# A change to a kernel

A Trainium2 kernel in raw Bass. Each change is traced through the code before it is run; then its result is given, and at the end why.

## The inputs

From the reference program:

~~~python
kernel_name = 'mk_adaln_ffn_d4_seqx_r8_746b77'
~~~

The reference program's inputs, by name, type and shape:

~~~text
x: float32 [64, 32, 512]
itok_B_8_3872: int32 [64]
itok_B_1_14: int32 [64]
itok_B_0_7: int32 [64]
itok_B_9_3973: int32 [64]
L0_cond_log_dt: float32 [32]
L0_cond_C: float32 [32, 64, 2]
L0_cond_log_A_real: float32 [32, 64]
L0_cond_A_imag: float32 [32, 64]
L0_cond_D: float32 [32]
L0_ffn_weight_fp8: float8_e4m3fn [512, 512]
L0_ffn_weight_scale: float32 [1]
L1_cond_weight: float32 [16, 512, 512]
L1_ffn_w1: float32 [1376, 512]
L1_ffn_w2: float32 [1376, 512]
L1_ffn_w3: float32 [512, 1376]
L2_cond_W: float32 [512, 512]
L2_cond_Wr: float32 [8, 512]
L2_cond_A: float32 [8, 16, 512]
L2_cond_B: float32 [8, 512, 16]
L2_ffn_Wq: float32 [64, 512]
L2_ffn_Wr: float32 [48, 64]
L2_ffn_aux_keys: float32 [128, 64]
L2_ffn_aux_values: float32 [128, 512]
L2_ffn_Wvd: float32 [32, 512]
L2_ffn_Wvu: float32 [512, 32]
L2_ffn_Wu1: float32 [128, 512]
L2_ffn_bu1: float32 [128]
L2_ffn_Wu2: float32 [1, 128]
L2_ffn_bu2: float32 [1]
L2_ffn_gate_w1: float32 []
L2_ffn_gate_bias: float32 []
L2_ffn_log_rel: float32 [128]
L3_cond_conv_w: float32 [1, 1, 5]
L3_ffn_W: float32 [512, 512]
L3_ffn_b: float32 [512]
L3_ffn_A: float32 [512, 32]
L3_ffn_Bmat: float32 [32, 512]
L3_ffn_LiMEs: float32 [8, 32]
~~~

## The kernel

This version passes the check below. Parts that the changes do not touch are left out, as marked.

~~~python
import numpy as np
import concourse.bass as bass
from concourse import mybir
from contextlib import ExitStack
f32 = mybir.dt.float32
f16 = mybir.dt.float16
bf16 = mybir.dt.bfloat16
i32 = mybir.dt.int32
u8 = mybir.dt.uint8
u16 = mybir.dt.uint16
ALU = mybir.AluOpType
ACT = mybir.ActivationFunctionType
AX = mybir.AxisListType
P = 128
NB, S, D = 64, 32, 512
TOK = NB * S
DC = D // P
TB = 4
TW = TOK // TB
# ... lines 20 to 25 left out
GH = 2
HG = S // GH
ADAPT = 16
GB = 4
GX = 3
GA = 3
NGR = (NB + ADAPT * (GB - 1)) // GB
# ... lines 33 to 39 left out
HALF = 1408
SENT = 6
CMULT = LC + LA
# ... lines 43 to 50 left out
ROUND = float(1.5 * 2 ** 23)
# ... lines 52 to 59 left out
C_MUL = C_ID + P
C_IOTA = C_MUL + CMULT
# ... lines 62 to 64 left out
C_COLS = C_BND + len(BOUNDS)
# ... lines 66 to 76 left out
def build(nc, A, out):
    ctx = ExitStack()
    with ctx:
        def sb(name, shape, dt=f32):
            return ctx.enter_context(nc.sbuf_tensor(name, shape, dt))
        ps = ctx.enter_context(nc.psum_tensor("ps", [P, 8, 512], f32))
        kpad = nc.dram_tensor("kpad", [S, KROW], f32, kind="Internal")
        xkeep = nc.dram_tensor("xkeep", [P, DC, TOK], f32, kind="Internal")
        X = sb("X", [P, DC, TOK])
        Yp = sb("Yp", [P, DC * TOK + GB * S])
        Up = sb("Up", [P, DC, TOK + (GB - 1) * S])
        yf = Yp[:, 0:DC * TOK]
        Y = yf.rearrange("p (c n) -> p c n", c=DC)
# ... lines 90 to 99 left out
        w3f = W3T[:, :, :].rearrange("p a b -> p (a b)")
# ... lines 101 to 104 left out
        cst = sb("cst", [P, C_COLS])
# ... lines 106 to 121 left out
        HQ = S // 4
        ksb = w2f[:, n0:n0 + HQ * LC].rearrange("p (h m) -> p h m", h=HQ)
        kdk = w2f[:, n0 + HQ * LC:n0 + 2 * HQ * LC].rearrange("p (h m) -> p h m", h=HQ)
        n0 += 2 * HQ * LC
        sm = w2f[:, n0:n0 + 32 * S].rearrange("p (k h) -> p k h", h=S)
        zpad = w3f[0:S, 5120:5120 + PAD]
        strips = [T[:, i, :, :] for i in range(2)] + [
# ... lines 129 to 135 stand in the diff
        leni = sb("leni", [P, 2, NB], i32)
        lenf = sb("lenf", [P, 2, NB])
        mnat = sb("mnat", [P, DC, NB])
        idc_i = sb("idc_i", [NB, 1], i32)
        idr_i = sb("idr_i", [NB, NB], i32)
        idc = sb("idc", [NB, 1])
        keyc = sb("keyc", [NB, 1])
# ... lines 143 to 145 left out
        oneh = sb("oneh", [NB, NB + ADAPT + 1])
        cnt = sb("cnt", [1, 4, ADAPT])
        gmat = sb("gmat", [1, NGR, ADAPT])
        gord = sb("gord", [1, ADAPT + 1 + NGR])
        order = sb("order", [1, NB + ADAPT + 1 + NGR], i32)
        NWS, WSINC = 4, [16, 16, 32, 16]
# ... lines 152 to 280 left out
        ysm = w3f[hi64, 3072:3072 + 4 * 40].rearrange("p (a b) -> p a b", a=4)
        l3w = w3f[:, 3584:5632].rearrange("p (c o) -> p c o", c=DC)
        yd = yf[hi64, 0:TOK]
        G = yf[:, TOK:2 * TOK]
        tmp = [yf[:, 2 * TOK + i * TW:2 * TOK + (i + 1) * TW] for i in range(2)]
        zq = yf[:, 0:TOK]
        results = [region[:, i * TW:(i + 1) * TW] for region, k in
                   ((w1f, 4), (tf, 4), (rawf, 4), (yf[:, 3 * TOK + 2 * TW:], 2), (vf, 2)) for i in range(k)]
        zg = yf[0:2 * E, 3 * TOK:3 * TOK + TOK // 2]
        var = sb("var", [P, TT, 2])
        lv = sb("lv", [P, TT])
        lvs = sb("lvs", [P, 2])
        lrn = sb("lrn", [P, TT])
# ... lines 294 to 300 stand in the diff
                p_prep a_v1 p_v2 p_lg d_gl a_ge d_gate p_ha a_ha p_gx d_hg p_c2 a_c2 g_xc
                p_tr d_st p_q a_q p_gup a_gu p_lr a_lr p_sc d_am a_pr a_lv p_lv a_sg d_un a_gt
                d_pn p_pt a_pt p_aux d_x3 p_za a_zt d_yd d_ys a_yg d_gex p_gb a_g d_zg p_sl d_mx g_mx d_lg3 a_e3 d_th a_mk
                d_w3 p_wt a_wt p_pm d_zp p_o d_o""".split():
            s[n] = ctx.enter_context(nc.semaphore(n))
        block = ctx.enter_context(nc.Block())
        UNITS = [(1, c) for c in range(NH)] + [(3, q) for q in range(4)]
# ... lines 308 to 322 stand in the diff
        K_UP = [AD_LAST - (-(W12 - AD_LAST) * (n + 1) // UP_A) if n < UP_A else
                min(W12 - (-(PARTS - W12) * (n + 1 - UP_A) // UP_B), PARTS) for n in range(TB * NH)]
        assert K_UP[-1] == PARTS and K_AD[-1] == AD_LAST
        W3_FIRST = NH
        def normed(eng, u):
            if u == 0:
                eng.wait_ge(s["g_nrm"], 1)
# ... lines 330 to 335 stand in the diff
            return range(K[i - 1] if i else first, K[i])
        def units_between(a, b):
            return [u for u in range(NU) if a < LEV * (u + 1) <= b]
        def turns_ffn0(n):
            return units_between(K_FFN0[n - 3] if n >= 3 else 0, K_FFN0[n - 2]) if n >= 2 else []
        def turns_ad(a):
            return units_between(K_AD[a - 3] if a >= 3 else K_FFN0[-1], K_AD[a - 2]) if a >= 2 else []
        def turns_up(n):
            late = units_between(K_AD[-2], PARTS)
            at = {u: next(i for i in range(TB * NH) if K_UP[i] >= LEV * (u + 1)) + (1 if u >= NU - 2 else 2) for u in late}
            return [u for u in late if min(at[u], TB * NH - 1) == n]
        def unit_shape(u):
            return (HCH[UNITS[u][1]], 2 * D) if UNITS[u][0] == 1 else (P, HALF)
# ... lines 349 to 352 left out
        def quant_dests(u):
            kind, c = UNITS[u]
# ... lines 355 to 383 left out
        def tok(tb):
            return slice(tb * TW, (tb + 1) * TW)
# ... lines 386 to 388 left out
        def _(sp):
            halves = [slice(half * MODES, (half + 1) * MODES) for half in range(2)]
            sp.dma_start(sm[:, 0, :], A["log_dt"].partition_broadcast(P)).then_inc(s["l_s4"], 16)
            for r in halves:
                sp.dma_start(sm[r, 1, :], A["log_A_real"]).then_inc(s["l_s4"], 16)
                sp.dma_start(sm[r, 2, :], A["A_imag"]).then_inc(s["l_s4"], 16)
            sp.dma_start(cst[:, :], A["const"]).then_inc(s["l_cst"], 16)
            for r in halves:
                sp.dma_start(sm[r, 3, :], A["C_re"]).then_inc(s["l_s5"], 16)
                sp.dma_start(sm[r, 4, :], A["C_im"]).then_inc(s["l_s5"], 16)
            sp.dma_start(leni[:, 0, :], A["len0"].partition_broadcast(P)).then_inc(s["l_len"], 16)
            sp.dma_start(leni[:, 1, :], A["len3"].partition_broadcast(P)).then_inc(s["l_len"], 16)
            sp.dma_start(w0u, A["w0"].bitcast(u8).rearrange("(c p) o -> p c o", p=P)).then_inc(s["l_w0"], 16)
            sp.dma_start(wsc[:, :], A["w0scale"].partition_broadcast(P)).then_inc(s["l_w0"], 16)
            sp.wait_ge(s["g_dsk"], 1)
            for q in range(4):
                sp.dma_start(sm[q * 32:q * 32 + 1, 5, 0:HQ], A["Dskip"][q * HQ:(q + 1) * HQ].rearrange("(a h) -> a h", a=1)
                             ).then_inc(s["l_dsk"], 16)
            for c in range(DC):
                sp.dma_start(uc[:, c, :], A["xconv"][c]).then_inc(s["l_u"], 16)
            def load_unit(u):
                kind, c = UNITS[u]
                if u >= 2:
                    sp.wait_ge(s["m_ready"], 15 * (u - 1))
                    sp.wait_ge(s[f"l_raw{u % 2}"], 32 * (u // 2))
                slot = raw[:, u % 2, :]
                got = s[f"l_raw{u % 2}"]
                if kind == 1:
                    h = HCH[c]
                    sp.dma_start(slot[0:h, 0:D], A["w1"][c * P:c * P + h, :]).then_inc(got, 16)
                    sp.dma_start(slot[0:h, D:2 * D], A["w2"][c * P:c * P + h, :]).then_inc(got, 16)
                else:
                    g, q = c // 2, c % 2
                    o = q * (2 * HID - HALF)
                    for k in range(2):
                        cols = slice(k * HALF // 2, (k + 1) * HALF // 2)
                        sp.dma_start(slot[:, cols], A["w3"][g * P:(g + 1) * P, o + cols.start:o + cols.stop]
                                     ).then_inc(got, 16)
            load_unit(0)
            sp.dma_start(X[:, :, :], A["xT"].rearrange("(c p) n -> p c n", p=P)).then_inc(s["l_x"], 16)
            kv = kpad.ap()
            sp.wait_ge(s["d_zp0"], 1)
            sp.dma_start(kv[:, 0:PAD], zpad).then_inc(s["l_kpz"], 16)
# ... lines 432 to 435 left out
            sp.wait_ge(s["l_kpz"], 16)
            for g in range(HG):
                if g >= NS:
                    sp.wait_ge(s["p_conv"], g - NS + 1)
                    sp.wait_ge(s[f"l_strip{g % NS}"], 16 * (g // NS))
                if g * GH % HQ == 0:
# ... lines 442 to 454 stand in the diff
                if w == 2:
                    sp.dma_start(w3f[:, 2 * DC * D:2 * DC * D + (DC - 1) * D].rearrange("p (c o) -> p c o", c=DC - 1),
                                 A["wa"][a][0:(DC - 1) * P, :].rearrange("(c p) o -> p c o", p=P)).then_inc(s["l_wa2"], 16)
                    sp.dma_start(wb, A["wa"][a][(DC - 1) * P:, :]).then_inc(s["l_wa2"], 16)
                else:
                    dst = wd if w == 0 else w3f[:, DC * D:2 * DC * D] if w == 1 else w3f[:, 0:DC * D]
                    sp.dma_start(dst.rearrange("p (c o) -> p c o", c=DC),
                                 A["wa"][a].rearrange("(c p) o -> p c o", p=P)).then_inc(s[f"l_wa{w}"], 16)
            sp.wait_ge(s["p_conv"], HG)
            sp.wait_ge(s["d_w0"], 1)
            for a in range(NWS - 1):
                load_adapter(a)
# ... lines 467 to 473 stand in the diff
                        load_unit(u + 2)
                    sp.wait_ge(s["d_ord"], 1)
                    sp.wait_ge(s["p_ffn0"], TB * DC)
                else:
                    done = sp.value_load(order[0:1, NB + a - NWS + 1:NB + a - NWS + 2], min_val=0, max_val=NGR)
# ... lines 479 to 486 stand in the diff
            for u in units_between(K_AD[-1 - NWS], PARTS):
                if u + 2 < NU:
                    load_unit(u + 2)
            sp.wait_ge(s["m_ready"], 15 * NU)
            for dst, name in ((l2a, "l2a"), (l2u, "wu1"), (l2q, "wq"), (wvd, "wvd")):
                sp.dma_start(dst, A[name].rearrange("(c p) o -> p c o", p=P)).then_inc(s["l_late"], 16)
            sp.dma_start(l2b, A["l2b"]).then_inc(s["l_late"], 16)
            sp.wait_ge(s["p_qt"], QB[NU])
            sp.wait_ge(s["p_gu"], TB * NH)
            sp.dma_start(l2w, A["l2w"].rearrange("(c p) o -> p c o", p=P)).then_inc(s["l_late"], 16)
            sp.dma_start(avT, A["avT"].rearrange("(c p) o -> p c o", p=P)).then_inc(s["l_prep"], 16)
            sp.dma_start(wvu, A["wvu"]).then_inc(s["l_prep"], 16)
            sp.dma_start(aT, A["l3aT"]).then_inc(s["l_prep"], 16)
            sp.wait_ge(s["p_down"], done_step(1, "1", OH - 1))
            sp.wait_ge(s["d_mix"], MIX["T1", 1])
            sp.wait_ge(s["l_keep"], 16 * TB)
            for tb in range(TB):
                sp.dma_start(X[:, :, tok(tb)], xkeep.ap()[:, :, tok(tb)]).then_inc(s["l_back"], 16)
            sp.wait_ge(s["p_down"], done_step(1, "5", OH - 1))
            sp.dma_start(wz[:, :, ZA:YM], A["l3a"].rearrange("(c p) o -> p c o", p=P)).then_inc(s["l_l3"], 16)
# ... lines 507 to 510 left out
            sp.dma_start(l3w, A["l3w"].rearrange("(c p) o -> p c o", p=P)).then_inc(s["l_l3w"], 16)
            sp.wait_ge(s["a_zt"], TB)
            sp.wait_ge(s["d_ys"], 1)
            for oc in range(DC):
                sp.dma_start(zq[oc * RANK:(oc + 1) * RANK, :], zt[ZA:YM, :]).then_inc(s["l_zq"], 16)
            for n in range(TB * DC):
                tb, oc = n // DC, n % DC
                sp.wait_ge(s["d_o"], n + 1)
                sp.dma_start(out[oc * P:(oc + 1) * P, tok(tb)], results[n]).then_inc(s["l_out"], 16)
            sp.wait_ge(s["l_out"], 16 * TB * DC)
        @block.gpsimd
        def _(pool):
            nc.gpsimd.memset(sm[:, 5, :], 0.0).then_inc(s["g_dsk"], 1)
            nc.gpsimd.memset(kdk, 0.0).then_inc(s["g_dsk"], 1)
            pool.dma_start(idc_i[:, :], A["ids"].rearrange("(n a) -> n a", a=1)).then_inc(s["l_ids"], 16)
            pool.dma_start(idr_i[:, :], A["ids"].partition_broadcast(NB)).then_inc(s["l_ids"], 16)
# ... lines 527 to 540 left out
                src = A["lang"][q]
                pool.dma_start(lan_i[q * S:(q + 1) * S, :], src.partition_broadcast(S)).then_inc(s["l_sml"], 16)
            pool.wait_ge(s["l_dsk"], 64)
            pool.wait_ge(s["g_dsk"], 2)
            nc.gpsimd.tensor_copy(kdk[:, :, 0], sm[:, 5, 0:HQ]).then_inc(s["g_dsk"], 1)
            h, w = unit_shape(0)
            pool.wait_ge(s["d_rmx"], 1)
# ... lines 548 to 553 stand in the diff
            pool.wait_ge(s["d_x1"], TB * DC)
            pool.sem_inc(s["g_xs"], g0 - GB + 1)
            for i, b in enumerate(first):
                pool.tensor_copy(Y[:, :, (g0 + i) * S:(g0 + i + 1) * S], X[:, :, bass.ds(b * S, S)]).then_inc(s["g_xs"], 1)
            with pool.Fori((g0 + 14) // 4, NB // 4) as t:
                bs = [pool.value_load(order[0:1, bass.ds(t * 4 + i, 1)], min_val=0, max_val=NB - 1) for i in range(4)]
                for i, b in enumerate(bs):
                    pool.tensor_copy(Y[:, :, bass.ds(t * (4 * S) + i * S, S)], X[:, :, bass.ds(b * S, S)]).then_inc(s["g_xs"], 1)
            nc.gpsimd.memset(Yp[:, DC * TOK:], 0.0).then_inc(s["g_xs"], GB)
            pool.wait_ge(s["l_back"], 16 * TB)
            for tb in range(TB - 2):
                pool.wait_ge(s["d_mix"], MIX["C21" if tb == 0 else "C12", 0, OH - 1])
                with pool.Fori(0, TW // S // 4) as t:
                    bs = [pool.value_load(order[0:1, bass.ds(t * 4 + (tb * (TW // S) + i), 1)], min_val=0, max_val=NB - 1)
                          for i in range(4)]
                    for i, b in enumerate(bs):
                        pool.tensor_tensor(X[:, :, bass.ds(b * S, S)], X[:, :, bass.ds(b * S, S)],
                                           fo[tb][:, :, bass.ds(t * (4 * S) + i * S, S)], ALU.add
                                           ).then_inc(s["g_x2"], 1)
            pool.wait_ge(s["p_down"], done_step(1, "5", OH - 1))
            nc.gpsimd.memset(wz[:, :, 2 * E:ZA], 0.0).then_inc(s["g_pad"], 1)
# ... lines 575 to 583 left out
        def _(act):
# ... lines 585 to 592 left out
            def level(m):
                u, i = divmod(m, LEV)
                h, w = unit_shape(u)
                normed(act, u)
                if m >= 2:
                    act.wait_ge(s["m_used"], m - 1)
                nc.scalar.activation(above[0:h, m % 2, 0:w], raw[0:h, u % 2, 0:w], ACT.Relu,
                                     scale=STEEP, bias=cst[0:h, C_BND + i:C_BND + i + 1]).then_inc(s["m_ready"], 1)
            def evac_quant(u):
                for m, pairs in enumerate(quant_dests(u)):
                    act.wait_ge(s["p_qt"], QB[u] + m + 1)
# ... lines 604 to 619 stand in the diff
            for i, b in enumerate(first):
                act.activation(Y[:, :, (GX + i) * S:(GX + i + 1) * S], X[:, :, bass.ds(b * S, S)], ACT.Copy
                               ).then_inc(s["a_xs"], 1)
            evac_quant(1)
            for a in range(ADAPT):
                for k in parts_of(K_AD, a, K_FFN0[-1]):
                    level(k)
                lo, hi = bounds[a:a + 2]
                with act.If(lo < hi), act.Fori(lo, hi) as g:
                    t = act.value_load(order[0:1, bass.ds(g + (NB + ADAPT + 1), 1)], min_val=0, max_val=NB - 1)
                    act.wait_ge(s["p_ad"], g + 2)
                    act.wait_ge(s["ad_out"], g + NG)
                    act.activation(Up[:, :, bass.ds(t * S, GB * S)],
                                   gslot[:, bass.ds(g % NG, 1), :, :].rearrange("p a c n -> p (a c) n"),
                                   ACT.Copy).then_inc(s["ad_out"], 1)
                for u in turns_ad(a):
                    evac_quant(u)
            def layer1_out(p):
                for o in range(OH):
                    act.wait_ge(s["p_down"], done_step(p, "1", o))
                    if p:
                        act.wait_ge(s["d_mix"], MIX["U3", p - 1, o])
                    nc.scalar.activation(u1[o], ps[:, BANK1["1"] + o, :], ACT.Copy).then_inc(s["a_out1"], 1)
                for o in range(OH):
                    act.wait_ge(s["p_c10"], OH * p + o + 1)
                    if p:
                        act.wait_ge(s["d_mix"], MIX["T4", p])
                    nc.scalar.activation(fo[2 * p + 1][:, OH + o, :], ps[:, BANK1["c"] + o, :], ACT.Copy).then_inc(s["a_out1"], 1)
# ... lines 648 to 666 left out
            act.wait_ge(s["m_used"], 15 * NU)
            nc.scalar.activation(v1, ps[0:VB, 5, 0:NSLOT], ACT.Copy).then_inc(s["a_v1"], 1)
            nc.scalar.activation(rk, ps[0:RDIM, 4, 0:NSLOT], ACT.Copy, scale=float(RDIM ** -0.5)).then_inc(s["a_rk"], 1)
            nc.scalar.activation(wrn, ps[0:RDIM, 4, NSLOT:NSLOT + BOT], ACT.Copy).then_inc(s["a_rk"], 1)
            act.wait_ge(s["p_w16"], 1)
            nc.scalar.activation(wz[:, :, E:2 * E], ps[:, 6, 0:DC * E].rearrange("p (c e) -> p c e", c=DC),
                                 ACT.Copy).then_inc(s["a_w16"], 1)
            act.wait_ge(s["p_v2"], 1)
            nc.scalar.activation(v2, ps[:, 7, :], ACT.Copy).then_inc(s["a_v2"], 1)
            nc.scalar.activation(v2T, ps[:, 5, :].rearrange("p (c k) -> p c k", c=DC), ACT.Copy).then_inc(s["a_v2"], 1)
            act.wait_ge(s["p_rke"], 1)
            nc.scalar.activation(kk[0:BOT, 0:NSLOT], ps[0:BOT, 4, 256:256 + NSLOT], ACT.Copy).then_inc(s["a_kk"], 1)
            act.wait_ge(s["d_x2"], NB)
            act.wait_ge(s["g_x2"], NB // 2)
            def logits(tb):
                act.wait_ge(s["p_lgt"], tb + 1)
                if tb:
                    act.wait_ge(s["p_lg"], tb)
                nc.scalar.activation(lgT, ps[:, 1, 0:P], ACT.Copy).then_inc(s["a_lgt"], 1)
# ... lines 686 to 725 left out
            def turned(tb):
                act.wait_ge(s["p_pt"], tb + 1)
                nc.scalar.activation(PT[:, tok(tb)], ps[:, 4 + tb % 2, :], ACT.Copy).then_inc(s["a_pt"], 1)
            def slices(tb):
                act.wait_ge(s["p_za"], tb + 1)
                nc.scalar.activation(zt[:, tok(tb)], ps[0:YM, tb, :], ACT.Copy).then_inc(s["a_zt"], 1)
# ... lines 732 to 739 left out
            for tb in range(TB):
                act.wait_ge(s["p_gb"], tb + 1)
                nc.scalar.activation(G[:, tok(tb)], ps[:, tb % 2, :], ACT.Copy).then_inc(s["a_g"], 1)
# ... lines 743 to 746 left out
            for k in range(2):
                act.wait_ge(s["p_wt"], k + 1)
                nc.scalar.activation(wT[:, k * 512:(k + 1) * 512], ps[0:E, k, :], ACT.Copy).then_inc(s["a_wt"], 1)
        @block.tensor
        def _(pe):
            def mm(o, l, r, start, stop, **kw):
                return nc.tensor.matmul(o, l, r, start=start, stop=stop, **kw)
            pe.wait_ge(s["d_pp"], 1)
            pe.wait_ge(s["d_kz"], 1)
# ... lines 756 to 760 left out
            pe.wait_ge(s["l_cst"], 16)
# ... lines 762 to 764 left out
            mm(ps[0:1, 5, NB:NB + ADAPT + 1], ones[0:NB, 0:1], oneh[:, NB:], True, True).then_inc(s["p_ord"], 1)
            def turn_unit(u):
                kind, c = UNITS[u]
                pe.wait_ge(s["d_dq"], u + 1)
                n = QB[u]
                acc = acc_of(u)
                groups = []
                if kind == 1:
                    h = HCH[c]
                    for m in range(2):
                        groups.append([(ps[:, QBANK[n + m], k * P:k * P + h],
                                        acc[0:h, m * D + k * P:m * D + (k + 1) * P], h) for k in range(DC)])
                else:
                    o = (c % 2) * (HALF - HID)
                    for m, c0 in enumerate(range(0, NH, 4)):
                        groups.append([(ps[0:HCH[i], QBANK[n + m], (i - c0) * P:(i - c0 + 1) * P],
                                        acc[:, o + i * P:o + i * P + HCH[i]], P) for i in range(c0, min(c0 + 4, NH))])
                for m, group in enumerate(groups):
                    if free_bank(n + m):
                        pe.wait_ge(s["a_qt"], free_bank(n + m))
                    elif n + m < 2:
                        pe.wait_ge(s["d_k"], 1)
                    else:
                        pe.wait_ge(s["d_x1"], TB * DC)
                    for dst, src, h in group:
# ... lines 790 to 825 stand in the diff
            for a in range(ADAPT):
                lo, hi = bounds[a:a + 2]
                pe.wait_ge(s[f"l_wa{a % NWS}"], WSINC[a % NWS] * (a // NWS + 1))
                with pe.If(lo < hi), pe.Fori(lo, hi) as g:
                    t = pe.value_load(order[0:1, bass.ds(g + (NB + ADAPT + 1), 1)], min_val=0, max_val=NB - 1)
                    pe.wait_ge(s["d_xs"], GX)
                    pe.wait_ge(s["a_xs"], GA)
                    pe.wait_ge(s["ad_out"], g + 1)
                    pe.wait_ge(s["g_xs"], t + 1)
                    for oc in range(DC):
                        for c in range(DC):
                            last = mm(gslot[:, bass.ds(g % NG, 1), oc, :].rearrange("p a n -> p (a n)"),
                                      WS[a % NWS][c][:, oc * P:(oc + 1) * P],
                                      Yp[:, bass.ds(t * S + c * TOK, GB * S)], c == 0, c == DC - 1)
# ... lines 840 to 865 left out
            def step(p, kind, o):
# ... lines 867 to 869 left out
                if kind == "1":
                    if p:
                        pe.wait_ge(s["d_mix"], MIX["U2", p - 1, o])
                    pe.wait_ge(s["d_h"], 1 + max(UPS.index((lo, c)) for c in range(NH)))
                    terms = [(A11[:, k, oc], H[lo, k]) for k in range(KH)]
                elif kind == "2":
                    if p:
                        pe.wait_ge(s["a_out1"], out_done("C10", p - 1, o))
                    terms = [(A12[:, k, oc], H[lo, KH + k]) for k in range(KH)]
                    rest = (oc, lo)
                elif kind == "6":
                    if p:
                        pe.wait_ge(s["d_mix"], MIX["C21", p - 1, o])
                    pe.wait_ge(s["d_mix"], MIX["T2", p])
                    terms = [(S2[:, k, oc], T2[k]) for k in range(KH)]
                elif kind == "3":
                    pe.wait_ge(s["d_mix"], MIX["C12", p - 1, o] if p else MIX["S4"])
                    pe.wait_ge(s["d_h"], 1 + max(UPS.index((hi, c)) for c in range(NH)))
# ... lines 888 to 906 left out
                if rest:
                    cols, tb = rest
# ... lines 909 to 1139 left out
        def _(dve):
            V = nc.vector
            count = [0]
            def link(ins):
                count[0] += 1
                ins.then_inc(s["v_step"], 1)
                dve.wait_ge(s["v_step"], count[0])
            def tt(o, a, b, op):
                link(V.tensor_tensor(o, a, b, op))
            def ts(o, a, x, y, op0, op1):
                link(V.tensor_scalar(o, a, x, y, op0, op1))
            def stt(o, a, x, b, op0, op1):
                link(V.scalar_tensor_tensor(out=o, in0=a, scalar=x, in1=b, op0=op0, op1=op1))
# ... lines 1153 to 1179 left out
            f_, n_ = sl_[8], sl_[13]
# ... lines 1181 to 1235 left out
            dve.wait_ge(s["g_dsk"], 3)
            V.tensor_tensor(ksb, ps[:, 6, 0:HQ * LC].rearrange("p (h c) -> p h c", c=LC), kdk, ALU.add).then_inc(s["d_k"], 1)
            dve.wait_ge(s["l_ids"], 32)
# ... lines 1239 to 1249 left out
            def start_unit(u):
                h, w = unit_shape(u)
                nb = w // BLK
                dve.wait_ge(s[f"l_raw{u % 2}"], 32 * (u // 2 + 1))
                r = raw[0:h, u % 2, 0:w].rearrange("p (n k) -> p n k", k=BLK)
                am_ = amax[0:h, u % 2, 0:nb]
                if u == 1:
                    normed(dve, 0)
                link(V.tensor_reduce(am_, r, AX.X, ALU.max, apply_absolute_value=True))
                link(V.tensor_scalar(rmax[0:h, 0:nb], am_, 0.0, None, ALU.is_equal))
                tt(rmax[0:h, 0:nb], rmax[0:h, 0:nb], am_, ALU.add)
                V.reciprocal(rmax[0:h, 0:nb], rmax[0:h, 0:nb]).then_inc(s["d_rmx"], 1)
                dve.wait_ge(s["d_rmx"], u + 1)
                if u == 0:
                    return
                V.tensor_tensor(r, r, rmax[0:h, 0:nb].unsqueeze(2).to_broadcast([h, nb, BLK]), ALU.mult
                                ).then_inc(s["d_nrm"], 1)
                normed(dve, u)
            def level(m):
                u, i = divmod(m, LEV)
                h, w = unit_shape(u)
                ac = acc_of(u)[0:h, 0:w]
                if m == LEV:
                    for q in range(4):
                        dve.wait_ge(s[f"l_kp{q}"], 16)
                if i == 0 and banks_before(u):
                    dve.wait_ge(s["p_qt"], banks_before(u))
                if i == 5 and u + 1 < NU:
                    start_unit(u + 1)
                dve.wait_ge(s["m_ready"], m + 1)
                src = above[0:h, m % 2, 0:w]
                if i == 0:
                    V.tensor_scalar(ac, src, float(STEPS[0]), float(NF4[0]), ALU.min, ALU.add
                                    ).then_inc(s["m_used"], 1)
                else:
                    V.scalar_tensor_tensor(out=ac, in0=src, scalar=float(STEPS[i]), in1=ac,
                                           op0=ALU.min, op1=ALU.add).then_inc(s["m_used"], 1)
                dve.wait_ge(s["m_used"], m + 1)
                if i == LEV - 1:
                    nb = w // BLK
                    acb = ac.rearrange("p (n k) -> p n k", k=BLK)
                    V.tensor_tensor(acb, acb, amax[0:h, u % 2, 0:nb].unsqueeze(2).to_broadcast([h, nb, BLK]), ALU.mult
                                    ).then_inc(s["d_dq"], 1)
# ... lines 1293 to 1350 stand in the diff
            dve.wait_ge(s["d_conv"], HG)
            for c in range(DC):
                link(V.tensor_scalar(mnat[:, c, :], lenf[:, 1, :], cst[:, C_L + c:C_L + c + 1], None, ALU.is_gt))
            for a in range(ADAPT):
                for k in parts_of(K_AD, a, K_FFN0[-1]):
                    level(k)
            def hidden(n):
# ... lines 1358 to 1361 left out
                if n == X_FIRST:
                    dve.wait_ge(s["l_keep"], 16 * TB)
                    dve.wait_ge(s["a_xs"], GA)
                    dve.wait_ge(s["g_xs"], NB - GB + 1)
# ... lines 1366 to 1396 left out
            def mix(o, a, b, op):
                V.tensor_tensor(o, a, b, op).then_inc(s["d_mix"], 1)
            def sums1(p):
# ... lines 1400 to 1404 left out
                dve.wait_ge(s["d_mix"], MIX["T1", p])
# ... lines 1406 to 1410 left out
            def sums4(p):
                dve.wait_ge(s["p_down"], done_step(p, "2", OH - 1))
                dve.wait_ge(s["d_mix"], MIX["T2", p])
# ... lines 1414 to 1483 left out
            V.tensor_scalar(akT[0:BOT, :], akT[0:BOT, :], float(BOT ** -0.5), None, ALU.mult).then_inc(s["d_ak"], 1)
# ... lines 1485 to 1505 left out
            V.tensor_copy(wz[:, :, YM:], mnat[:, :, :]).then_inc(s["d_wz"], 1)
            dve.wait_ge(s["l_l3w"], 16)
            V.tensor_copy(wz[:, :, 0:E], l3w[:, :, 0:E]).then_inc(s["d_wz"], 1)
# ... lines 1509 to 1670 left out
~~~

## The check

Each version is built for the chip and then run in the instruction-level simulator with its race detector on. The run must end, and the outputs must be finite and agree with the reference within bounds. A version can fail by a data race, a semaphore race, a deadlock, NaN or inf, wrong values, a read of memory that it has not written, or a refusal by the build. The simulator fills memory that was never written with NaN and refuses most reads of bytes that still belong to an earlier tile.

## Change 1, to the kernel above

~~~diff
--- before.py
+++ after.py
@@ -129,7 +129,10 @@
             w3f[:, 2048 + i * GH * D:2048 + (i + 1) * GH * D].rearrange("p (k l) -> p k l", k=GH) for i in range(3)]
         NS = len(strips)
         w0u = w1f[:, 4992:5504].bitcast(u8).rearrange("p (c o) -> p c o", c=DC)
-        w0 = w3f[:, 0:2048].rearrange("p (c o) -> p c o", c=DC)
+        w0 = w3f[:, 0:DC * D // 2].bitcast(bf16).rearrange("p (c o) -> p c o", c=DC)
+        stage = [yf[:, 6144 + i * TW:6144 + (i + 1) * TW] for i in range(4)]
+        pieces = [[yf[:, (q * 3 + j) * 1024:(q * 3 + j + 1) * 1024].bitcast(bf16).rearrange("p (c n) -> p c n", c=DC)
+                   for j in range(3)] for q in range(2)]
         h16a = acc[:, 0:1024].bitcast(u16).rearrange("p (c o) -> p c o", c=DC)
         h16b = raw[:, 1, 0:1024].bitcast(u16).rearrange("p (c o) -> p c o", c=DC)
         wsc = sb("wsc", [P, 1])
@@ -294,7 +297,7 @@
         den = sb("den", [P, TT])
         gq = sb("gq", [P, 6, TT])
         s = {}
-        for n in """l_zq g_xs a_xs d_nrm m_ready m_used g_nrm d_xs p_w16 a_rk a_v2 p_rke a_kk g_pad d_wz p_va a_va p_lgt a_lgt l_l3 a_w16 d_w16 d_ak d_rmx g_x2 l_cst l_s4 l_s5 l_w0 l_u l_x l_len l_ids l_kpz l_kp0 l_kp1 l_kp2 l_kp3 l_dsk g_dsk d_kz l_keep l_back l_strip0 l_strip1 l_strip2 l_strip3 l_strip4 l_raw0 l_raw1 l_wa0 l_wa1 l_wa2 l_wa3 l_late l_prep l_l3w p_c10 d_mix a_out1
+        for n in """l_zq g_xs a_xs d_nrm m_ready m_used g_nrm d_xs p_w16 a_rk a_v2 p_rke a_kk g_pad d_wz p_va a_va p_lgt a_lgt l_l3 a_w16 d_w16 d_ak d_rmx g_x2 l_cst l_s4 l_s5 l_w0 l_u l_x l_len l_ids l_kpz l_kp0 l_kp1 l_kp2 l_kp3 l_dsk g_dsk d_kz l_keep l_back l_strip0 l_strip1 l_strip2 l_strip3 l_strip4 l_raw0 l_raw1 l_wa0 l_wa1 l_wa2 l_wa3 l_late l_prep l_l3w p_c10 d_mix a_p1 a_p2 d_res g_p3 a_out1
                 l_sml l_diag l_bm l_out d_sl
                 v_step d_ones d_zp0 d_ang a_ang d_pp p_k d_k d_w0 p_conv d_conv p_ffn0 d_x1
                 d_oneh p_ord d_ord p_ad ad_out  d_dq p_qt a_qt p_gu a_silu d_h p_down d_x2
@@ -308,15 +311,26 @@
         NU = len(UNITS)
         LEV = len(BOUNDS)
         PARTS = LEV * NU
-        NCV, NF0, NAD = 10, 26, 50
-        UP_A, UP_B = 21, 21
-        BANKS0 = [4, 5, 0, 1, 2, 3]
+        NCV, NF0, NAD = 8, 16, 50
+        UP_A, UP_B = 24, 18
+        GB0 = HG // TB
+        SLOTS0 = [("c", g) for g in range(2 * GB0)]
+        for t in range(TB):
+            SLOTS0 += [("f", t * DC + oc) for oc in range(DC)] + [("c", g) for g in range((t + 2) * GB0, min((t + 3) * GB0, HG))]
+        SLOTS0 = [x for x in SLOTS0 if x[0] == "f" or x[1] < HG]
+        BANKS0 = [4, 5] * 4 + [4, 5, 0, 1, 2, 3, 4, 5]
         BANKS_ST = [3, 2, 5, 3]
         BANKS_AUX = [6, 7, 4, 5]
         BANKS3 = [2, 3, 6, 7, 4, 5, 0, 1]
         QB = np.cumsum([0] + [2 if k == 1 else (NH + 3) // 4 for k, _ in UNITS]).tolist()
-        K_CONV = [min(max(g - 4, 0), NCV) for g in range(HG)]
-        K_FFN0 = [NCV + min(2 * (n + 1), NF0) for n in range(TB * DC)]
+        K0, have = {}, 0
+        for kind, i in SLOTS0:
+            have += (i >= HG - NCV) if kind == "c" else (i + 1) * NF0 // (TB * DC) - i * NF0 // (TB * DC)
+            K0[kind, i] = have
+        K_FFN0 = [K0["f", n] for n in range(TB * DC)]
+        def parts0(slot):
+            i = SLOTS0.index(slot)
+            return range(K0[SLOTS0[i - 1]] if i else 0, K0[slot])
         AD_LAST = K_FFN0[-1] + NAD
         K_AD = [K_FFN0[-1] + (a + 1) * NAD // ADAPT for a in range(ADAPT)]
         W12 = LEV * NH
@@ -330,6 +344,10 @@
             else:
                 eng.wait_ge(s["d_nrm"], u)
         QBANK = [6 + i % 2 if i < QB[2] else 4 + i % 4 for i in range(QB[NU])]
+        def piece_at(g):
+            return g // GB0 % 2, slice(g % GB0 * GH * NB, (g % GB0 + 1) * GH * NB)
+        def staged(g):
+            return stage[g % 4].rearrange("p (c n) -> p c n", c=DC)
         def free_bank(i):
             return max([j + 1 for j in range(i) if QBANK[j] == QBANK[i]], default=0)
         def parts_of(K, i, first=0):
@@ -442,13 +460,11 @@
                     sp.wait_ge(s[f"l_kp{g * GH // HQ}"], 16)
                 sp.dma_start(strips[g % NS], bass.AP(kpad, g * GH * KROW + 1, [[1, P], [KROW, GH], [1, D]])
                              ).then_inc(s[f"l_strip{g % NS}"], 16)
-                if g == NS - 1:
+                if g == HG - 4:
                     sp.wait_ge(s["d_w0"], 1)
                     load_unit(1)
-                for u in units_between(K_CONV[g - NS - 1] if g > NS else 0, K_CONV[g - NS]) if g >= NS else []:
-                    load_unit(u + 2)
             def keep(tb):
-                sp.wait_ge(s["d_x1"], (tb + 1) * DC)
+                sp.wait_ge(s["d_x1"], TB * DC)
                 sp.dma_start(xkeep.ap()[:, :, tok(tb)], X[:, :, tok(tb)]).then_inc(s["l_keep"], 16)
             def load_adapter(a):
                 w = a % NWS
@@ -467,7 +483,6 @@
             for tb in range(TB - 1):
                 for u in units_between(K_FFN0[tb * DC - 1] if tb else 0, K_FFN0[tb * DC + DC - 1]):
                     load_unit(u + 2)
-                keep(tb)
             for a in range(NWS - 1, ADAPT):
                 if a == NWS - 1:
                     for u in units_between(K_FFN0[(TB - 1) * DC - 1], K_FFN0[-1]):
@@ -479,8 +494,8 @@
                     sp.wait_ge(s["p_ad"], done + 1)
                     sp.wait_ge(s[f"l_wa{a % NWS}"], WSINC[a % NWS] * (a // NWS))
                 load_adapter(a)
-                if a == NWS:
-                    keep(TB - 1)
+                if NWS <= a < NWS + TB:
+                    keep(a - NWS)
                 if a >= NWS:
                     for u in units_between(K_AD[a - NWS - 1] if a > NWS else K_FFN0[-1], K_AD[a - NWS]):
                         load_unit(u + 2)
@@ -548,6 +563,11 @@
             r = raw[0:h, 0, 0:w].rearrange("p (n k) -> p n k", k=BLK)
             nc.gpsimd.tensor_tensor(r, r, rmax[0:h, 0:w // BLK].unsqueeze(2).to_broadcast([h, w // BLK, BLK]),
                                     ALU.mult).then_inc(s["g_nrm"], 1)
+            for g in range(HG):
+                pool.wait_ge(s["a_p2"], g + 1)
+                q, cols = piece_at(g)
+                nc.gpsimd.tensor_tensor(pieces[q][2][:, :, cols], staged(g), pieces[q][1][:, :, cols], ALU.subtract
+                                        ).then_inc(s["g_p3"], 1)
             pool.wait_ge(s["d_ord"], 1)
             g0 = GX + GA
             first = [pool.value_load(order[0:1, g0 + i:g0 + i + 1], min_val=0, max_val=NB - 1) for i in range(14)]
@@ -604,16 +624,33 @@
                     for dst, src in pairs:
                         last = nc.scalar.activation(dst, src, ACT.Copy)
                     last.then_inc(s["a_qt"], 1)
+            def first_piece(g):
+                q, cols = piece_at(g)
+                act.wait_ge(s["d_conv"], g + 1)
+                if g >= 2 * GB0:
+                    act.wait_ge(s["p_ffn0"], DC * (g // GB0 - 1))
+                nc.scalar.activation(pieces[q][0][:, :, cols], staged(g), ACT.Copy).then_inc(s["a_p1"], 1)
+            def second_piece(g):
+                q, cols = piece_at(g)
+                act.wait_ge(s["d_res"], g + 1)
+                nc.scalar.activation(pieces[q][1][:, :, cols], staged(g), ACT.Copy).then_inc(s["a_p2"], 1)
             bounds = []
-            for k in range(K_FFN0[-1]):
-                level(k)
-                if k == LEV + 9:
-                    evac_quant(0)
-                if k == NCV:
-                    act.wait_ge(s["d_ord"], 1)
-                if k >= NCV and len(bounds) <= ADAPT:
-                    a = len(bounds)
-                    bounds.append(act.value_load(order[0:1, NB + a:NB + a + 1], min_val=0, max_val=NGR))
+            for kind, i in SLOTS0:
+                for k in parts0((kind, i)):
+                    level(k)
+                if kind == "c":
+                    first_piece(i)
+                    if i:
+                        second_piece(i - 1)
+                else:
+                    if i == 0:
+                        act.wait_ge(s["d_ord"], 1)
+                    if i == 2 * DC:
+                        second_piece(HG - 1)
+                    if i == 3 * DC:
+                        evac_quant(0)
+                    for a in range(len(bounds), min(len(bounds) + 2, ADAPT + 1)):
+                        bounds.append(act.value_load(order[0:1, NB + a:NB + a + 1], min_val=0, max_val=NGR))
             act.sem_inc(s["ad_out"], NG)
             first = [act.value_load(order[0:1, GX + i:GX + i + 1], min_val=0, max_val=NB - 1) for i in range(GA)]
             act.wait_ge(s["d_x1"], TB * DC)
@@ -790,36 +827,48 @@
                         last = nc.tensor.transpose(dst, src, ident[0:h, 0:h])
                     last.then_inc(s["p_qt"], 1)
             pe.wait_ge(s["l_u"], 16 * DC)
-            for g in range(HG):
+            def conv(g):
                 pe.wait_ge(s[f"l_strip{g % NS}"], 16 * (g // NS + 1))
-                if g >= 6:
-                    pe.wait_ge(s["d_conv"], g - 5)
-                if g == 5:
-                    pe.wait_ge(s["d_ord"], 1)
-                bank = ps[:, g % 6, :].rearrange("p (c k b) -> p c k b", c=DC, k=GH)
+                if g >= 4:
+                    pe.wait_ge(s["d_conv"], g - 3)
+                bank = ps[:, g % 4, :].rearrange("p (c k b) -> p c k b", c=DC, k=GH)
                 for k in range(GH):
                     h = g * GH + k
                     for lag in range(DC):
                         last = mm(bank[:, lag:, k, :], strips[g % NS][:, k, lag * P:(lag + 1) * P],
                                   uc[:, 0:DC - lag, h * NB:(h + 1) * NB], lag == 0, lag == DC - 1)
                 last.then_inc(s["p_conv"], 1)
-            pe.wait_ge(s["d_conv"], HG)
-            pe.wait_ge(s["d_w0"], 1)
-            pe.wait_ge(s["d_ord"], 1)
             bounds = []
-            for n in range(TB * DC):
-                tb, oc = n // DC, n % DC
-                if n >= len(BANKS0):
-                    pe.wait_ge(s["d_x1"], n - len(BANKS0) + 1)
+            def ffn0(n):
+                t, oc = n // DC, n % DC
+                if n == 0:
+                    pe.wait_ge(s["d_w0"], 1)
+                    pe.wait_ge(s["d_ord"], 1)
+                if oc == 0:
+                    pe.wait_ge(s["a_p1"], (t + 1) * GB0)
+                    pe.wait_ge(s["a_p2"], (t + 1) * GB0)
+                    pe.wait_ge(s["g_p3"], (t + 1) * GB0)
+                before = [m for m in range(n) if BANKS0[m] == BANKS0[n]]
+                if before:
+                    pe.wait_ge(s["d_x1"], before[-1] + 1)
+                elif n >= 2 * DC:
+                    pe.wait_ge(s["d_conv"], HG)
                 for c in range(DC):
-                    last = mm(ps[:, BANKS0[n % len(BANKS0)], :], w0[:, c, oc * P:(oc + 1) * P], Y[:, c, tok(tb)], c == 0, c == DC - 1)
+                    for j in range(3):
+                        last = mm(ps[:, BANKS0[n], :], w0[:, c, oc * P:(oc + 1) * P], pieces[t % 2][j][:, c, :],
+                                  c == 0 and j == 0, c == DC - 1 and j == 2)
                 last.then_inc(s["p_ffn0"], 1)
-                for u in turns_ffn0(n):
-                    if u == 0:
-                        turn_unit(u)
-                if n < TB * DC - 1:
-                    bounds += [pe.value_load(order[0:1, NB + a:NB + a + 1], min_val=0, max_val=NGR)
-                               for a in range(len(bounds), min(len(bounds) + 2, ADAPT + 1))]
+            for kind, i in SLOTS0:
+                if kind == "c":
+                    conv(i)
+                else:
+                    ffn0(i)
+                    for u in turns_ffn0(i):
+                        if u == 0:
+                            turn_unit(u)
+                    if i < TB * DC - 1:
+                        for a in range(len(bounds), min(len(bounds) + 2, ADAPT + 1)):
+                            bounds.append(pe.value_load(order[0:1, NB + a:NB + a + 1], min_val=0, max_val=NGR))
             turn_unit(1)
             pe.wait_ge(s["ad_out"], NG)
             pe.sem_inc(s["p_ad"], 1)
@@ -1293,58 +1342,75 @@
                     dve.wait_ge(s["d_dq"], u + 1)
             def conv_out(g):
                 dve.wait_ge(s["p_conv"], g + 1)
-                V.tensor_tensor(Y.rearrange("p c (b s) -> p c s b", s=S)[:, :, g * GH:(g + 1) * GH, :],
-                                ps[:, g % 6, :].rearrange("p (c k b) -> p c k b", c=DC, k=GH),
+                if g >= 4:
+                    dve.wait_ge(s["g_p3"], g - 3)
+                V.tensor_tensor(stage[g % 4].rearrange("p (c k b) -> p c k b", c=DC, k=GH),
+                                ps[:, g % 4, :].rearrange("p (c k b) -> p c k b", c=DC, k=GH),
                                 mnat[:, :, :].unsqueeze(2).to_broadcast([P, DC, GH, NB]), ALU.mult
                                 ).then_inc(s["d_conv"], 1)
-            start_unit(0)
-            dve.wait_ge(s["l_w0"], 32)
-            link(V.tensor_copy(h16a, w0u))
-            link(V.tensor_scalar(h16b, h16a, 0x7F, 7, ALU.bitwise_and, ALU.logical_shift_left))
-            link(V.tensor_scalar(h16a, h16a, 0x80, 8, ALU.bitwise_and, ALU.logical_shift_left))
-            link(V.tensor_tensor(h16a, h16a, h16b, ALU.bitwise_or))
-            V.tensor_scalar(w0, h16a.bitcast(f16), 256.0, None, ALU.mult).then_inc(s["d_w0"], 1)
-            dve.wait_ge(s["p_ord"], 1)
-            link(V.tensor_copy(order[:, 0:NB], ps[0:1, 5, 0:NB]))
-            n_, m_, w_, e_ = (cnt[:, i, :] for i in range(4))
-            link(V.tensor_copy(gord[:, 0:ADAPT + 1], ps[0:1, 5, NB:NB + ADAPT + 1]))
-            tt(n_, gord[:, 1:ADAPT + 1], gord[:, 0:ADAPT], ALU.subtract)
-            ts(m_, n_, 1.0 / GB, 0.5 - 0.5 / GB, ALU.mult, ALU.add)
-            ts(m_, m_, ROUND, None, ALU.add, ALU.bypass)
-            ts(m_, m_, ROUND, None, ALU.subtract, ALU.bypass)
-            link(V.memset(gord[:, 0:1], 0.0))
-            link(V.tensor_copy(gord[:, 1:ADAPT + 1], m_))
-            step = 1
-            while step < ADAPT:
-                link(V.tensor_copy(w_, gord[:, 1:ADAPT + 1]))
-                tt(gord[:, 1 + step:ADAPT + 1], w_[:, step:], w_[:, 0:ADAPT - step], ALU.add)
-                step *= 2
-            giota = cst[0:1, C_IOTA:C_IOTA + NGR]
-            tt(gmat[:, :, :], giota.unsqueeze(2).to_broadcast([1, NGR, ADAPT]),
-               gord[:, 1:ADAPT + 1].unsqueeze(1).to_broadcast([1, NGR, ADAPT]), ALU.is_ge)
-            stt(e_, m_, -float(GB), n_, ALU.mult, ALU.add)
-            tt(gmat[:, :, :], gmat[:, :, :], cnt[:, 3:4, :].to_broadcast([1, NGR, ADAPT]), ALU.mult)
-            link(V.tensor_reduce(gord[:, ADAPT + 1:], gmat[:, :, :], AX.X, ALU.add))
-            stt(gord[:, ADAPT + 1:], giota, float(GB), gord[:, ADAPT + 1:], ALU.mult, ALU.add)
-            V.tensor_copy(order[:, NB:], gord[:, :]).then_inc(s["d_ord"], 1)
+            def rest_of(g):
+                q, cols = piece_at(g)
+                dve.wait_ge(s["a_p1"], g + 1)
+                V.tensor_tensor(staged(g), staged(g), pieces[q][0][:, :, cols], ALU.subtract).then_inc(s["d_res"], 1)
+            def dequantise_w0():
+                dve.wait_ge(s["l_w0"], 32)
+                link(V.tensor_copy(h16a, w0u))
+                link(V.tensor_scalar(h16b, h16a, 0x7F, 7, ALU.bitwise_and, ALU.logical_shift_left))
+                link(V.tensor_scalar(h16a, h16a, 0x80, 8, ALU.bitwise_and, ALU.logical_shift_left))
+                link(V.tensor_tensor(h16a, h16a, h16b, ALU.bitwise_or))
+                V.tensor_scalar(w0, h16a.bitcast(f16), 256.0, None, ALU.mult).then_inc(s["d_w0"], 1)
+            def order_sequences():
+                dve.wait_ge(s["p_ord"], 1)
+                link(V.tensor_copy(order[:, 0:NB], ps[0:1, 5, 0:NB]))
+                n_, m_, w_, e_ = (cnt[:, i, :] for i in range(4))
+                link(V.tensor_copy(gord[:, 0:ADAPT + 1], ps[0:1, 5, NB:NB + ADAPT + 1]))
+                tt(n_, gord[:, 1:ADAPT + 1], gord[:, 0:ADAPT], ALU.subtract)
+                ts(m_, n_, 1.0 / GB, 0.5 - 0.5 / GB, ALU.mult, ALU.add)
+                ts(m_, m_, ROUND, None, ALU.add, ALU.bypass)
+                ts(m_, m_, ROUND, None, ALU.subtract, ALU.bypass)
+                link(V.memset(gord[:, 0:1], 0.0))
+                link(V.tensor_copy(gord[:, 1:ADAPT + 1], m_))
+                step = 1
+                while step < ADAPT:
+                    link(V.tensor_copy(w_, gord[:, 1:ADAPT + 1]))
+                    tt(gord[:, 1 + step:ADAPT + 1], w_[:, step:], w_[:, 0:ADAPT - step], ALU.add)
+                    step *= 2
+                giota = cst[0:1, C_IOTA:C_IOTA + NGR]
+                tt(gmat[:, :, :], giota.unsqueeze(2).to_broadcast([1, NGR, ADAPT]),
+                   gord[:, 1:ADAPT + 1].unsqueeze(1).to_broadcast([1, NGR, ADAPT]), ALU.is_ge)
+                stt(e_, m_, -float(GB), n_, ALU.mult, ALU.add)
+                tt(gmat[:, :, :], gmat[:, :, :], cnt[:, 3:4, :].to_broadcast([1, NGR, ADAPT]), ALU.mult)
+                link(V.tensor_reduce(gord[:, ADAPT + 1:], gmat[:, :, :], AX.X, ALU.add))
+                stt(gord[:, ADAPT + 1:], giota, float(GB), gord[:, ADAPT + 1:], ALU.mult, ALU.add)
+                V.tensor_copy(order[:, NB:], gord[:, :]).then_inc(s["d_ord"], 1)
             dve.wait_ge(s["l_len"], 32)
             link(V.tensor_copy(lenf[:, :, :], leni[:, :, :]))
             for c in range(DC):
                 link(V.tensor_scalar(mnat[:, c, :], lenf[:, 0, :], cst[:, C_L + c:C_L + c + 1], None, ALU.is_gt))
-            for g in range(HG):
-                for k in parts_of(K_CONV, g):
+            start_unit(0)
+            for kind, i in SLOTS0:
+                for k in parts0((kind, i)):
                     level(k)
-                conv_out(g)
-            dve.wait_ge(s["l_x"], 16)
-            for n in range(TB * DC):
-                tb, oc = n // DC, n % DC
-                if n == (TB - 1) * DC:
-                    first = [dve.value_load(order[0:1, i:i + 1], min_val=0, max_val=NB - 1) for i in range(GX)]
-                for k in parts_of(K_FFN0, n, K_CONV[-1]):
-                    level(k)
-                dve.wait_ge(s["p_ffn0"], n + 1)
-                V.scalar_tensor_tensor(out=X[:, oc, tok(tb)], in0=ps[:, BANKS0[n % len(BANKS0)], :], scalar=wsc[:, 0:1],
-                                       in1=X[:, oc, tok(tb)], op0=ALU.mult, op1=ALU.add).then_inc(s["d_x1"], 1)
+                if kind == "c":
+                    conv_out(i)
+                    if i:
+                        rest_of(i - 1)
+                    if i == 1:
+                        dequantise_w0()
+                    if i == 3:
+                        order_sequences()
+                    continue
+                if i == 0:
+                    dve.wait_ge(s["l_x"], 16)
+                if i == 2 * DC:
+                    rest_of(HG - 1)
+                if i == (TB - 1) * DC:
+                    first = [dve.value_load(order[0:1, j:j + 1], min_val=0, max_val=NB - 1) for j in range(GX)]
+                t, oc = i // DC, i % DC
+                dve.wait_ge(s["p_ffn0"], i + 1)
+                xs = X[:, oc, :].rearrange("p (b s) -> p s b", s=S)[:, t * GB0 * GH:(t + 1) * GB0 * GH, :]
+                V.scalar_tensor_tensor(out=xs, in0=ps[:, BANKS0[i], :].rearrange("p (s b) -> p s b", b=NB), scalar=wsc[:, 0:1],
+                                       in1=xs, op0=ALU.mult, op1=ALU.add).then_inc(s["d_x1"], 1)
             dve.wait_ge(s["d_x1"], TB * DC)
             for i, b in enumerate(first):
                 dve.tensor_copy(Y[:, :, i * S:(i + 1) * S], X[:, :, bass.ds(b * S, S)]).then_inc(s["d_xs"], 1)
~~~

### Trace

1. The hunks, in order.
 - Views: `w0` becomes bf16 in `w3f[:, 0:1024]`; `stage` is four 512-word slots at `yf` 6144..8192; `pieces` is six 1024-word bf16 areas at `yf` 0..6144.
 - Semaphores `a_p1 a_p2 d_res g_p3` are added.
 - Schedule: `NCV, NF0` go from 10, 26 to 8, 16; `UP_A, UP_B`, `BANKS0` and `K_FFN0` change; `SLOTS0`, `K0` and `parts0` are new.
 - Helpers `piece_at` and `staged` are added.
 - SP: `load_unit(1)` moves to g == HG-4, and `keep` moves into the adapter loop.
 - Pool: a third-piece loop is added.
 - ACT: first and second pieces, with levels and `evac_quant(0)` re-slotted.
 - PE: conv on banks 0..3, and ffn0 with three bf16 terms interleaved.
 - DVE: staging, remainders, w0 and ordering moved into slots, strided X update.

2. Schedule by hand. HG = 16 and GB0 = 4, so `SLOTS0` is c0..c7, f0..f3, c8..c11, f4..f7, c12..c15, f8..f11, f12..f15. Convs add one part from i >= 8 and each f adds one. `K_FFN0` is therefore 1..4, 9..12, 17..20, 21..24, and the total before the adapters is 24. The old code had 10 + 26 = 36.

3. Staging ring. `conv_out(g)` writes `stage[g % 4]` after `g_p3 >= g-3`. At g = 4 that is g_p3 >= 1, which means Pool has finished slot 0's last read. ACT reads after `d_conv >= g+1`; DVE rewrites in place after `a_p1 >= g+1`; ACT rereads after `d_res >= g+1`; Pool reads after `a_p2 >= g+1`. At g = 15 DVE waits g_p3 >= 12, which covers g = 11. Each hand-over has its wait, so no race appears.

4. Piece halves. g = 8 reuses q = 0, guarded by `p_ffn0 >= DC * (g // GB0 - 1)` = 4, so ffn0(0..3) have finished reading. g = 12 waits for 8. PE reads block t after a_p1, a_p2 and g_p3 reach 4(t+1). Areas 0..6144 and 6144..8192 are disjoint. Pool reads SBUF only, which the Trainium skill's GPSIMD page requires, since that engine has no PSUM port.

5. PSUM banks. conv(g) uses g % 4 after d_conv >= g-3. f0..f9 use banks 4 and 5, with `d_ord` waited at n = 0 because DVE reads the ordering result from bank 5. f10 is the first on bank 0 and takes the branch `n >= 2 * DC`, waiting d_conv 16; f11..f13 do the same for banks 1..3. f14 and f15 wait d_x1 for f8 and f9. `raw[:, 1]`, which holds `h16b` while w0 is dequantised, is loaded only after d_w0. These close.

6. Early stalls. DVE level 5 falls in slot c9 and calls `start_unit(1)`, which waits l_raw1 32. SP issues that load at g = 12 after p_conv >= 8 (with NS = 5). conv(7) was needed for DVE's own earlier slot c7, so SP is released. f0 needs pieces of g = 0..3; `rest_of(6)` precedes it. Fine.

7. Unit 0's turn. `turns_ffn0(n)` takes u = 0 where K_FFN0[n-3] < LEV <= K_FFN0[n-2]. LEV is `len(BOUNDS)`, whose definition is left out, but `m_ready` and `m_used` are waited at `15 * NU` while they receive LEV per unit, and `load_unit` uses 15 per unit; LEV is 15. With K_FFN0[7] = 12 and K_FFN0[8] = 17, n = 10. Level 14 falls in slot c14, so d_dq 1 arrives before DVE's f8. ACT's `evac_quant(0)` is at f12. Whether DVE's level 15 waits on p_qt depends on the left-out `banks_before`; nothing is claimed there.

8. Unit 1's turn. Is unit 1 dequantised when the code after the ffn0 loop asks for it? Its last level is 29. The slots run levels 0..23 only, whereas the old count of 36 included 29. In the new schedule K_AD[0] = 24 + 3 = 27 and K_AD[1] = 24 + 6 = 30, so level 29 belongs to adapter step a = 1.

9. The unchanged consumers. PE, right after the slots, issues `turn_unit(1)`, which begins `pe.wait_ge(s["d_dq"], u + 1)`, that is d_dq >= 2. DVE raises d_dq only `if i == LEV - 1`, so the second increment comes from level 29, which first waits `m_ready >= 30`.

10. Who supplies m_ready 30? ACT, in `level(29)`, inside `for a in range(ADAPT)`. Before that loop ACT executes `evac_quant(1)`, which waits `p_qt >= QB[1] + 1` = 3. Unit 0 gives two p_qt increments, and the third can only come from PE's `turn_unit(1)`. So PE waits for DVE's level 29, DVE for ACT's level 29, and ACT for PE's turn of unit 1. ACT has issued 24 levels at that point, so m_ready stays at 24 and DVE stops at level 24.

11. Could another LEV dissolve the cycle? Escape needs 2·LEV <= 24, so LEV <= 12. With that LEV the `15 * NU` waits could never be met by LEV·NU increments, and in the old schedule unit 2 would finish by level 36 without being in any turn list. LEV is not that small.

12. Other signs of the same mismatch: `turns_ad(3)` is units_between(27, 30), which yields u = 1, so unit 1 would be evacuated a second time even if the cycle were absent. SP's a = 5 trip also treats unit 1 as finishing among the adapters. The X update view `[P, 8, 64]` matches the `(s b)` column order, and K_UP ends at 225 for NH = 11.

13. Weighing: the staging, banks and pieces have waits that close them. The three-engine cycle on d_dq, m_ready and p_qt is certain on every schedule, and is reached right after the ffn0 phase. The run is forecast to stop there without finishing.

Verdict before the run: it deadlocks (chance of passing: 4 in 100).

### Result

The version deadlocked.

~~~text
DeadlockException: Deadlock detected!
simulate(): machine quiescent with 8 timeline(s) still parked — deadlock:
  Core 0: PE waits for DVE, DVE waits for ACT, ACT waits for PE.
  The program has branches, so an instruction said to be still to come may never run.
  Core 0: PE is stuck at I-3781 (EventSemaphore, just before kernel.py:827): d_dq (Sem187) is 1 and must be >= 2. DVE I-7417 (TensorTensor, kernel.py:1340) would add 1, but comes 11 instructions after I-7400, where DVE is stuck; 13 more instructions would add to it.
  Core 0: DVE is stuck at I-7400 (TensorScalarPtr, kernel.py:1334): m_ready (Sem104) is 24 and must be >= 25. ACT I-1474 (Activation, kernel.py:619) would add 1, but comes 3 instructions after I-1469, where ACT is stuck; 200 more instructions would add to it.
  Core 0: ACT is stuck at I-1469 (Activation, kernel.py:625): p_qt (Sem188) is 2 and must be >= 3. PE I-3785 (Matmult, kernel.py:827) would add 1, but comes 4 instructions after I-3781, where PE is stuck; 33 more instructions would add to it.
  Core 0: PL is stuck at I-849 (EventSemaphore, just after kernel.py:582): l_back (Sem142) is 0 and must be >= 64. SP I-386 (DMACopy, kernel.py:519) would add 16, but comes 122 instructions after I-156, where SP is stuck; 3 more instructions would add to it.
  Core 0: SP is stuck at I-156 (EventSemaphore, just before kernel.py:477): p_ad (Sem185) is 0 and must be >= 1. PE I-3792 (EventSemaphore, just after kernel.py:827) would add 1, but comes 9 instructions after I-3781, where PE
~~~

## Trying a fix

Steps 8 to 10 found it: d_dq 1 of 2 stops PE, m_ready 24 of 25 DVE, p_qt 2 of 3 ACT. Step 12 gives the cure: turns_ad(3) already schedules unit 1, so the fixed turn_unit(1) and evac_quant(1) must go.

~~~diff
--- before.py
+++ after.py
@@ -658,5 +658,4 @@
                 act.activation(Y[:, :, (GX + i) * S:(GX + i + 1) * S], X[:, :, bass.ds(b * S, S)], ACT.Copy
                                ).then_inc(s["a_xs"], 1)
-            evac_quant(1)
             for a in range(ADAPT):
                 for k in parts_of(K_AD, a, K_FFN0[-1]):
@@ -870,5 +869,4 @@
                         for a in range(len(bounds), min(len(bounds) + 2, ADAPT + 1)):
                             bounds.append(pe.value_load(order[0:1, NB + a:NB + a + 1], min_val=0, max_val=NGR))
-            turn_unit(1)
             pe.wait_ge(s["ad_out"], NG)
             pe.sem_inc(s["p_ad"], 1)
~~~

PE and ACT now enter the adapters after 24 levels; level 29 comes at a = 1 and unit 1 is turned and evacuated at a = 3. The message's 1 + 33 outstanding p_qt increments, against 32 due, suggest that PE's left-out loop also turns unit 1, so the total becomes QB[NU] = 34. SP's load of unit 3 needs only adapters 0 and 1. Risks are left-out bank waits and later faults that the deadlock hid, in the up phase or the values. Chance of passing: 77 in 100.

The patched version passed the check.

The pass confirms that removing the fixed calls cures the ring; neither deletion was run alone, and a chip was not tried. The forecast's "needs only adapters 0 and 1" is false: `load_unit(3)` also waits for `m_ready` 30 and `l_raw1` 32. The 32 due rests on NH = 11, which the first message bears out: `m_ready` at 24 with 1 + 200 to come makes 225, that is 15 levels for each of 15 units, of which four are of kind 3. That PE's left-out loop turns unit 1 was inferred; the pass supports it, since SP still waits for `p_qt` to reach `QB[NU]` and the fixed call is gone. The staging and bf16 pieces stay; unit 1's turn is given up as work before the adapters.

## Why change 1 failed

Each engine's stream blocks at its first unmet wait, so a call fixed between two phases may wait only for work that its producers can finish without anything that comes after that wait in the blocked stream; the rule comes from the code. In the old order all 36 levels of the slots, unit 1's last among them, preceded both calls. A chip would hang too, since the Trainium skill's page on debugging hangs names unsatisfiable semaphore waits as a cause.

The trace in hindsight. The forecast was right, and steps 8 to 10 decided it; they hold. One clause of step 11 is false: with LEV at most 12, the old `turns_ffn0` would have listed unit 2 (for LEV 12 at n = 14, between 34 and 36), and only the `if u == 0` test in the PE loop would have kept it from being turned. The rejection of a smaller LEV still stands on the `15 * NU` waits. Step 7's doubt over `banks_before` is settled by the runs: DVE passed level 15 in the first, and the patched version finished. Step 12 used NH = 11, whose definition is left out; the message's `m_ready` counts agree with it. Its second fault, unit 1 evacuated again through `turns_ad(3)`, is absent from the patched version, where that trip is the one that evacuates it.

To carry over. When a change moves work out of one phase into a later one, recompute which item each hard-coded call between the phases consumes, and check that no step which produces that item stands, on any engine in the chain, behind a wait for the item or for what the call makes of it.
